# Splitting the per-chunk store of scanned rows to the DRAM state table into eight partial stores on the scalar queue

A Trainium2 kernel in raw Bass, reviewed for correctness before it was run.

## The reference

~~~python
import numpy as np
import jax
import jax.numpy as jnp
def _softmax(x, axis=-1):
    return jax.nn.softmax(x, axis=axis)
def _gelu(x):
    return jax.nn.gelu(x, approximate=True)
def _silu(x):
    return jax.nn.silu(x)
def _sigmoid(x):
    return jax.nn.sigmoid(x)
def _layernorm(x, axis=-1, eps=1e-05):
    m = jnp.mean(x, axis=axis, keepdims=True)
    v = jnp.var(x, axis=axis, keepdims=True)
    return (x - m) / jnp.sqrt(v + eps)
def _scatter_add(tgt, idx, src, axis=0):
    return tgt.at[idx].add(src)
def _segment_sum(src, seg, n):
    return jax.ops.segment_sum(src, seg, n)
kernel_name = 'mk_gnn_preln_d1_gnn_r8_719f78'
def setup_inputs(seed: int=0):
    np.random.seed(seed)
    _w = jnp.asarray
    def _rec_inputs():
        import jax
        import jax.numpy as jnp
        _gk = jax.random.key(seed)
        x = -0.000202 + 1 * jax.random.normal(jax.random.fold_in(_gk, 1), (12500, 128), jnp.float32)
        _s = jax.random.randint(jax.random.fold_in(_gk, 2), (100000,), 0, 12500, jnp.int32)
        _d = jax.random.randint(jax.random.fold_in(_gk, 3), (100000,), 0, 12500, jnp.int32)
        _loop = jnp.arange(12500, dtype=jnp.int32)
        src = jnp.concatenate([_s, _d, _loop])
        dst = jnp.concatenate([_d, _s, _loop])
        _o = jnp.argsort(dst, stable=True)
        src = src[_o]
        dst = dst[_o]
        edge_attr_128 = -8.513e-05 + 0.999844 * jax.random.normal(jax.random.fold_in(_gk, 12), (212500, 128), jnp.float32)
        edge_weight1 = jax.random.uniform(jax.random.fold_in(_gk, 13), (212500, 1), jnp.float32, 0.0, 0.999998)
        return (x, src, dst, edge_attr_128, edge_weight1)
    x, src, dst, edge_attr_128, edge_weight1 = _rec_inputs()
    def _L0_gnn_setup():
        import jax, jax.numpy as jnp
        import numpy as np
        import math
        NUM_HEADS = 8
        HEAD_DIM = 16
        SCALE = 1.0 / math.sqrt(HEAD_DIM)
        def _segment_softmax(logits, seg, num):
            m = jax.ops.segment_max(logits, seg, num_segments=num)
            m = jax.lax.stop_gradient(jnp.where(jnp.isfinite(m), m, 0.0))
            e = jnp.exp(logits - m[seg])
            den = jax.ops.segment_sum(e, seg, num_segments=num)
            den = jnp.where(den == 0, 1.0, den)
            return e / den[seg]
        key = jax.random.key(seed)
        ks = jax.random.split(key, 9)
        N, E, F = (6250, 80000, 128)
        node_h = jax.random.normal(ks[0], (N, F), jnp.float32)
        edge_h = jax.random.normal(ks[1], (E, F), jnp.float32)
        distance = jax.random.uniform(ks[2], (E, 1), jnp.float32, minval=0.1, maxval=1.0)
        src = jax.random.randint(ks[3], (E,), 0, N, jnp.int32)
        dst = jax.random.randint(ks[4], (E,), 0, N, jnp.int32)
        def lin(k):
            kw, kb = jax.random.split(k)
            W = jax.random.normal(kw, (F, F), jnp.float32) / math.sqrt(F)
            b = jax.random.normal(kb, (F,), jnp.float32) * 0.02
            return (W, b)
        Wq, bq = lin(ks[5])
        Wk, bk = lin(ks[6])
        Wv, bv = lin(ks[7])
        Wo, bo = lin(ks[8])
        lam = jnp.array(1.0, jnp.float32)
        return dict(node_h=node_h, edge_h=edge_h, distance=distance, Wq=Wq, bq=bq, Wk=Wk, bk=bk, Wv=Wv, bv=bv, Wo=Wo, bo=bo, lam=lam, src=src, dst=dst)
    _L0_gnn_all = _L0_gnn_setup()
    _L0_gnn_in = {k: v for k, v in _L0_gnn_all.items() if k in ('Wq', 'bq', 'Wk', 'bk', 'Wv', 'bv', 'Wo', 'bo', 'lam')}
    del _L0_gnn_all
    return {'x': x, 'src': src, 'dst': dst, 'edge_attr_128': edge_attr_128, 'edge_weight1': edge_weight1, 'L0_gnn_Wq': _L0_gnn_in['Wq'], 'L0_gnn_bq': _L0_gnn_in['bq'], 'L0_gnn_Wk': _L0_gnn_in['Wk'], 'L0_gnn_bk': _L0_gnn_in['bk'], 'L0_gnn_Wv': _L0_gnn_in['Wv'], 'L0_gnn_bv': _L0_gnn_in['bv'], 'L0_gnn_Wo': _L0_gnn_in['Wo'], 'L0_gnn_bo': _L0_gnn_in['bo'], 'L0_gnn_lam': _L0_gnn_in['lam']}
def reference(x, src, dst, edge_attr_128, edge_weight1, L0_gnn_Wq, L0_gnn_bq, L0_gnn_Wk, L0_gnn_bk, L0_gnn_Wv, L0_gnn_bv, L0_gnn_Wo, L0_gnn_bo, L0_gnn_lam):
    import jax
    import jax.numpy as jnp
    def _L0_gnn_ref(node_h, edge_h, distance, Wq, bq, Wk, bk, Wv, bv, Wo, bo, lam, src, dst):
        import jax, jax.numpy as jnp
        import numpy as np
        import math
        NUM_HEADS = 8
        HEAD_DIM = 16
        SCALE = 1.0 / math.sqrt(HEAD_DIM)
        def _segment_softmax(logits, seg, num):
            m = jax.ops.segment_max(logits, seg, num_segments=num)
            m = jax.lax.stop_gradient(jnp.where(jnp.isfinite(m), m, 0.0))
            e = jnp.exp(logits - m[seg])
            den = jax.ops.segment_sum(e, seg, num_segments=num)
            den = jnp.where(den == 0, 1.0, den)
            return e / den[seg]
        N = node_h.shape[0]
        q = (node_h @ Wq.T + bq).reshape(N, NUM_HEADS, HEAD_DIM)
        k = (edge_h @ Wk.T + bk).reshape(-1, NUM_HEADS, HEAD_DIM)
        v = (node_h @ Wv.T + bv).reshape(N, NUM_HEADS, HEAD_DIM)
        qs, qd = (q[src], q[dst])
        in_m = jnp.sum(qs * k, axis=-1)
        out_m = jnp.sum(qd * k, axis=-1)
        diag_m = jnp.sum(qs * qd, axis=-1)
        att = jnp.power(distance, lam)
        score = (_segment_softmax(in_m * SCALE, dst, N) + _segment_softmax(out_m * SCALE, dst, N) + _segment_softmax(diag_m * SCALE, dst, N)) * att
        h = jax.ops.segment_sum(score[..., None] * v[dst], dst, num_segments=N)
        h = h.reshape(N, NUM_HEADS * HEAD_DIM)
        out = h @ Wo.T + bo
        return jax.nn.leaky_relu(out, negative_slope=0.1)
    h = jnp.maximum(_layernorm(x, axis=-1), 0.0)
    x = x + _L0_gnn_ref(h, edge_attr_128, edge_weight1, L0_gnn_Wq, L0_gnn_bq, L0_gnn_Wk, L0_gnn_bk, L0_gnn_Wv, L0_gnn_bv, L0_gnn_Wo, L0_gnn_bo, L0_gnn_lam, src, dst)
    return x
_drawn_inputs = setup_inputs
def setup_inputs(seed=0):
    import zlib
    import numpy as np
    out = dict(_drawn_inputs(seed))
    spreads = {}
    factors = {'L0_gnn_bq': 40.855, 'L0_gnn_bk': 64.0, 'L0_gnn_bv': 3.508, 'L0_gnn_bo': 5.336}
    for name, (base, spread) in spreads.items():
        noise = np.random.default_rng([zlib.crc32(name.encode()), seed]).standard_normal(out[name].shape)
        drawn = base * np.exp(spread * noise) if base else spread * noise
        out[name] = jnp.asarray(drawn.astype(out[name].dtype))
    for name, factor in factors.items():
        out[name] = (out[name] * factor).astype(out[name].dtype)
    return out
~~~

## The kernel before

This version passed the check below.

Parts that the change does not touch are left out, as marked.

~~~python
from contextlib import ExitStack
import concourse.bass as bass
from concourse import mybir
ALU = mybir.AluOpType
ACT = mybir.ActivationFunctionType
AX_X = mybir.AxisListType.X
F32 = mybir.dt.float32
I32 = mybir.dt.int32
BF16 = mybir.dt.bfloat16
P = 128
N, E, F = 12500, 212500, 128
H, D = 8, 16
SCALE = 1.0 / D ** 0.5
EPS = 1e-5
SLOPE = 0.1
NT = -(-N // P)
NPAD = P * NT
HALF = NT // 14
NSTEP = NT // HALF
NCH = -(-E // (P * P))
T = NCH * P
EPAD = P * T
SUP = 16
NSUP = P // SUP
GRP = 4
NG = SUP // GRP
CH = 3 * H
CPS = CH // NSUP
W1 = P + 1
ROW = 3 * CH
BIG = 2.0 ** 100
NN = NT + 1
NCOL = NCH * NSUP
LB = 11
NB = NN // LB
TINY = 2.0 ** -63
assert NCOL >= NN and NB * LB == NN and NB % 2
def need(eng, sem, n):
    if not isinstance(n, int) or n > 0:
        eng.wait_ge(sem, n)
def gnn_kernel(nc, x, idx, dst_rows, dst_prev, dst_first, ea, dist, wqvT, bqv, wkT, bk, woT, bo, lam, ident_in,
               iota_in, square_in, out):
    q_tab = nc.dram_tensor("q_tab", (NPAD + P, F), F32, kind="Internal").ap()
    near_tab = nc.dram_tensor("near_tab", (3, EPAD), BF16, kind="Internal").ap()
    v_tab = nc.dram_tensor("v_tab", (NPAD, F), F32, kind="Internal").ap()
    state = nc.dram_tensor("state", (EPAD, ROW), F32, kind="Internal").ap()
# ... lines 47 to 49 left out
    out_v = out.rearrange("(p t) f -> p (t f)", p=P)
    state_v = state.rearrange("(p t) r -> p (t r)", p=P)
    with ExitStack() as ctx:
        def sb(name, shape, dt=F32):
            return ctx.enter_context(nc.sbuf_tensor(name, shape, dt))
        def sem(name):
            return ctx.enter_context(nc.semaphore(name))
# ... lines 57 to 61 left out
        first_f = sb("first_f", [P, T])
        nid = sb("nid", [P, NCOL + 1])
        nidh = sb("nidh", [P, NCOL])
        pen = sb("pen", [P, T], BF16)
        att = sb("att", [P, T])
# ... lines 67 to 71 left out
        node_pass(nc, locals())
        rows = sb("rows", [P, 2, P, ROW])
        edge_pass(nc, locals(), rows)
        finish_runs(nc, locals(), rows)
        out_pass(nc, locals())
def node_pass(nc, env):
# ... lines 78 to 82 left out
    NLOAD = 9
    with ExitStack() as ctx:
        def sb(name, shape, dt=F32):
            return ctx.enter_context(nc.sbuf_tensor(name, shape, dt))
        def psum(name, shape):
            return ctx.enter_context(nc.psum_tensor(name, shape, F32))
        def sem(name):
            return ctx.enter_context(nc.semaphore(name))
# ... lines 91 to 156 left out
        def _(sp):
# ... lines 158 to 169 left out
            def step_pair(w):
                for b in range(2):
                    k = 2 * w + b
                    need(sp, h_ready, k - 1)
                    sp.dma_start(xs[:, b, :, :], x_v[:, bass.ds(k * HALF * F, HALF * F)]).then_inc(x_in[b], 16)
            def store_pair(w):
                for b in range(2):
                    k = 2 * w + b
                    sp.wait_ge(qv_copied, k + 1)
                    sp.dma_start(q_v[:, bass.ds(k * HALF * F, HALF * F)], qs[:, b, :, :]).then_inc(q_out[b], 16)
                    sp.dma_start(v_v[:, bass.ds(k * HALF * F, HALF * F)], vs[:, b, :, :]).then_inc(q_out[b], 16)
            step_pair(0)
            with sp.Fori(1, NSTEP // 2) as w:
                step_pair(w)
                store_pair(w - 1)
# ... lines 185 to 201 left out
        def _(act):
# ... lines 203 to 212 left out
            act.wait_ge(made, 2)
            with act.Fori(0, NSTEP // 2) as w:
                for b in range(2):
                    node_step(2 * w + b, b)
# ... lines 217 to 221 left out
        def _(pe):
            def node_step(k, b):
                pe.wait_ge(h_ready, k + 1)
                need(pe, hT_copied, k)
                for j in range(HALF):
                    t = nc.tensor.transpose(hT_ps[:, j, :], hb[:, b, j, :], ident[:, :])
                t.then_inc(hT_ready, 1)
                pe.wait_ge(hT_copied, k + 1)
                need(pe, qv_copied, k)
                for j in range(HALF):
                    m = nc.tensor.matmul(qv_ps[:, j, :], hT[:, b, j, :], wqv_sb[:, :], start=True, stop=True)
# ... lines 233 to 235 left out
            node_step(1, 1)
            with pe.Fori(1, NSTEP // 2) as w:
                for b in range(2):
                    node_step(2 * w + b, b)
        @block.vector
        def _(dve):
# ... lines 242 to 260 left out
            def take_qv(k, w, b):
                dve.wait_ge(qv_ready, k + 1)
                need(dve, q_out[b], 32 * w)
                for o, c0 in ((qs, 0), (vs, F)):
                    c = nc.vector.tensor_tensor(o[:, b, :, :], qv_ps[:, 0:HALF, c0:c0 + F],
# ... lines 266 to 275 left out
            dve.wait_ge(consts, 16 * NLOAD)
            nc.vector.tensor_scalar(nidh[:, :], nid[:, 0:NCOL], 0.5, None, ALU.add).then_inc(step, 1)
            dve.wait_ge(dst_in, 32)
            nc.vector.tensor_copy(dst_f[:, :], dst_i[:, 0, :]).then_inc(step, 1)
# ... lines 280 to 297 left out
            nc.vector.scalar_tensor_tensor(out=whole_pen[:, :], in0=nfirst[:, 2:3], scalar=BIG, in1=cont_pen[:, :],
                                           op0=ALU.mult, op1=ALU.add).then_inc(step, 1)
            nc.vector.tensor_tensor(nfirst[:, 3:4], nfirst[:, 0:1], nid[:, NCOL:NCOL + 1], ALU.add).then_inc(step, 1)
            dve.wait_ge(step, 14)
            nc.vector.tensor_copy(fix_i[:, :], nfirst[:, 3:4]).then_inc(step, 1)
            pair(0)
            with dve.Fori(1, NSTEP // 2) as w:
                pair(w)
            nc.vector.tensor_copy(bk_parts[:, 0, :], bk_f[:, :]).then_inc(step, 1)
# ... lines 307 to 315 left out
            nc.vector.tensor_tensor(rel[:, :].rearrange("p (c i) -> p c i", i=P),
                                    dst_f[:, :].rearrange("p (c i) -> p c i", i=P),
                                    dst_f[:, ::P].unsqueeze(2).to_broadcast([P, NCH, P]), ALU.subtract
                                    ).then_inc(step, 1)
            dve.wait_ge(step, 20)
# ... lines 321 to 335 left out
def edge_pass(nc, env, rows):
    ident, wk_sb, bk3_sb, ones3_sb, square_sb, first_f, nid, nidh = (env[k] for k in (
        "ident", "wk_sb", "bk3_sb", "ones3_sb", "square_sb", "first_f", "nid", "nidh"))
    pen, att, last_i, has = (env[k] for k in ("pen", "att", "last_i", "has"))
    q_tab, idx, ea, state_v, near_tab, dst_rows = (env[k] for k in (
        "q_tab", "idx", "ea", "state_v", "near_tab", "dst_rows"))
    dst_first = env["dst_first"]
    near_v = near_tab.rearrange("j (p t) -> j p t", p=P)
    with ExitStack() as ctx:
        def sb(name, shape, dt=F32):
            return ctx.enter_context(nc.sbuf_tensor(name, shape, dt))
        def psum(name, shape):
            return ctx.enter_context(nc.psum_tensor(name, shape, F32))
        def sem(name):
            return ctx.enter_context(nc.semaphore(name))
        ea_sb = sb("ea_sb", [P, 2, SUP * P])
        bases = sb("bases", [1, 2, P], I32)
        idx_sb = sb("idx_sb", [P, 2, SUP], I32)
        near_sb = sb("near_sb", [5, 2, SUP * P], BF16)
        window = sb("window", [P, NG, GRP, F])
        onehot = sb("onehot", [P, 2, GRP * P])
# ... lines 357 to 365 left out
        sign_out = sb("sign_out", [P, T], BF16)
        signs = sb("signs", [P, NCOL])
        tile_f = sb("tile_f", [P, NN])
        tile_i = sb("tile_i", [P, NN], I32)
# ... lines 370 to 398 left out
        sums_ready = sem("sums_ready")
        rows_ready = sem("rows_ready")
        rows_out = sem("rows_out")
        ones_ready = sem("ones_ready")
        pool_turns = sem("pool_turns1")
# ... lines 404 to 408 left out
        le_ready = sem("le_ready")
        print("SBUF left", nc.sbuf_bytes_remaining() if callable(nc.sbuf_bytes_remaining) else nc.sbuf_bytes_remaining)
        block = ctx.enter_context(nc.Block())
        def over_chunks(eng, pair):
            for c in range(3):
                pair(c, 0)
                with eng.Fori(1, NSUP // 2) as h:
                    pair(c, h)
            with eng.Fori(3, NCH) as c:
                pair(c, 0)
                with eng.Fori(1, NSUP // 2) as h:
                    pair(c, h)
        def scanned(c, h, b):
            if isinstance(c, int) and isinstance(h, int) and (c - 1) * NSUP + 2 * h + b < 1:
                return None
            return None if isinstance(c, int) and c == 0 else (c - 1) * NSUP + 2 * h + b - 1
        @block.sync
        def _(sp):
            def load_bases(c):
                sp.dma_start(bases[0:1, bass.ds(c % 2, 1), :].rearrange("p a n -> p (a n)"),
                             dst_first[:, bass.ds(c * P, P)]).then_inc(bases_in, 16)
            def pair(c, h):
                if isinstance(h, int):
                    sp.wait_ge(bases_in, 16 * (c + 1))
                    if not isinstance(c, int) or c > 0:
                        load_bases(c + 1)
                for b in range(2):
                    u = c * NSUP + 2 * h + b
                    need(sp, prods_ready, NG * (u - 1))
                    sp.dma_start(idx_sb[:, b, :], idx[bass.ds(u, 1), :, :].rearrange("a p n -> (a p) n")
                                 ).then_inc(idx_in[b], 16)
                    sp.dma_start(near_sb[0:3, b, :].rearrange("j (r i) -> j r i", r=SUP),
                                 near_v[:, bass.ds((2 * h + b) * SUP, SUP), bass.ds(c * P, P)]
                                 ).then_inc(near_in[b], 16)
                    sp.dma_start(ea_sb[:, b, :], ea[bass.ds(u, 1), :, :].rearrange("a p n -> (a p) n")
                                 ).then_inc(ea_in[b], 16)
                    for g in range(NG):
                        _, base = nc.values_load_multi_w_load_instructions(
                            bases[0:1, bass.ds(c % 2, 1), bass.ds((2 * h + b) * SUP + g * GRP, GRP)].rearrange(
                                "p a n -> p (a n)"), engines=(mybir.EngineType.SP,),
                            min_val=0, max_val=N, skip_runtime_bounds_check_because="dst is a node's number")
                        need(sp, prods_ready, NG * (u - 1) + g + 1)
                        for j in range(GRP):
                            sp.dma_start(window[:, g, j, :], q_tab[bass.ds(base[j], P), :]
                                         ).then_inc(window_in[g], 16)
            sp.wait_ge(ones_ready, 1)
# ... lines 455 to 457 left out
            over_chunks(sp, pair)
            sp.wait_ge(bases_in, 16 * (NCH + 1))
        @block.gpsimd
        def _(pool):
            def pair(c, h):
                for b in range(2):
                    w = c * (NSUP // 2) + h
                    u = 2 * w + b
                    pool.wait_ge(idx_in[b], 16 * (w + 1))
                    for g in range(NG):
                        need(pool, prods_ready, NG * (u - 1) + g + 1)
                        pool.sem_inc(pool_turns, 1)
                        for j in range(GRP):
# ... lines 471 to 476 left out
            def batch(m, b):
                pool.wait_ge(batch_ready, m + 1)
                pool.sem_inc(pool_turns, 1)
                for j in range(LB):
                    pool.indirect_dma_start(out=rows_i[:, b, j * P:(j + 1) * P], out_offset=None, in_=dst_rows,
                                            in_offset=bass.IndirectOffsetOnAxis(ap=tile_b[:, b, j:j + 1], axis=0)
                                            ).then_inc(rows_in[b], 16)
            with pool.Fori(0, NB // 2) as m:
                batch(2 * m, 0)
                batch(2 * m + 1, 1)
            batch(NB - 1, 0)
        @block.tensor
        def _(pe):
            def squares(n, w, b, g):
                if g == 0:
                    pe.wait_ge(near_in[b], 16 * (w + 1))
                need(pe, onehot_ready, n - 1)
                nc.tensor.matmul(sq_ps[:, g % 2, :], square_sb[:, :], near_sb[:, b, g * GRP * P:(g + 1) * GRP * P],
                                 start=True, stop=True).then_inc(squares_ready, 1)
            def keys(n, w, b, g):
                if g == 0:
                    pe.wait_ge(ea_in[b], 16 * (w + 1))
                need(pe, prods_ready, n - 1)
                nc.tensor.matmul(k_ps[:, g % 2, :], ones3_sb[:, :], bk3_sb[:, :], start=True, stop=False,
                                 skip_group_check=True)
                for j in range(GRP):
                    t = g * GRP + j
                    m = nc.tensor.matmul(k_ps[:, g % 2, j * F:(j + 1) * F], ea_sb[:, b, t * P:(t + 1) * P],
                                         wk_sb[:, :], start=False, stop=True, skip_group_check=True)
                m.then_inc(k_ready, 1)
            def pick(n, u, g):
                pe.wait_ge(window_in[g], 16 * GRP * (u + 1))
                need(pe, qd_copied, n - 1)
                pe.wait_ge(onehot_ready, n + 1)
                for j in range(GRP):
                    m = nc.tensor.matmul(qd_ps[:, g % 2, j * F:(j + 1) * F], onehot[:, g % 2, j * P:(j + 1) * P],
                                         window[:, g, j, :], start=True, stop=True)
                m.then_inc(qd_ready, 1)
            def turn(v):
                pe.wait_ge(staged_ready, v + 1)
                for j in range(CPS):
                    t = nc.tensor.transpose(t_ps[:, j, :], staged[:, j, :], ident[:, :])
                t.then_inc(turned, 1)
            def pair(c, h):
                for b in range(2):
                    w = c * (NSUP // 2) + h
                    u = 2 * w + b
                    n = NG * u
                    squares(n, w, b, 0)
                    for g in range(NG):
                        if g + 1 < NG:
                            squares(n + g + 1, w, b, g + 1)
                        keys(n + g, w, b, g)
                        pick(n + g, u, g)
                        if g == 0 and scanned(c, h, b) is not None:
                            turn(scanned(c, h, b))
            over_chunks(pe, pair)
            with pe.Fori(NCOL - NSUP - 1, NCOL) as v:
                turn(v)
        @block.scalar
        def _(act):
            def pick_mask(n, g):
                act.wait_ge(squares_ready, n + 1)
                need(act, qd_ready, n - 1)
                nc.scalar.activation(onehot[:, g % 2, :], sq_ps[:, g % 2, :], ACT.Relu, bias=1.0, scale=-1.0
                                     ).then_inc(onehot_ready, 1)
            def take_qd(n, u, g):
                act.wait_ge(qd_ready, n + 1)
                need(act, prods_ready, n - NG + 1)
                nc.scalar.copy(qpair[:, g, 1, :], qd_ps[:, g % 2, :]).then_inc(qd_copied, 1)
            def count_tiles(u):
                need(act, signs_ready, u)
                nc.scalar.activation(sign_out[:, :], first_f[:, :], ACT.Sign, bias=nidh[:, bass.ds(u, 1)],
                                     scale=-1.0, accum_out=signs[:, bass.ds(u, 1)]).then_inc(signs_ready, 1)
            def stage(v):
                c, s = v // NSUP, v % NSUP
                act.wait_ge(logits_ready, NG * NSUP * (c + 1))
                nc.scalar.copy(staged[:, :, :],
                               logits[:, bass.ds(c % 2, 1), bass.ds(s * CPS, CPS), :].rearrange(
                                   "p a c i -> p (a c) i")).then_inc(staged_ready, 1)
                nc.scalar.copy(pen3[:, :, 1:W1],
                               pen[:, None, bass.ds(c * P, P)].to_broadcast([P, CPS, P]))
                act.wait_ge(rows_ready, v + 1)
                nc.scalar.copy(terms[:, 1:4, :, 0:1].rearrange("p k c o -> p k (c o)"),
                               rows[:, bass.ds((c + 1) % 2, 1), P - 1, :].rearrange("p a (k c) -> p (a k) c", k=3)[
                                   :, :, bass.ds(s * CPS, CPS)])
            def take_turned(v):
                act.wait_ge(turned, v + 1)
                nc.scalar.copy(terms[:, 1, :, 1:W1], t_ps[:, 0:CPS, :]).then_inc(terms_ready, 1)
            def exps(v):
                act.wait_ge(diffs_ready, v + 1)
                nc.scalar.activation(terms[:, 0:3:2, :, 1:W1], diffs[:, :, :, :], ACT.Exp, scale=SCALE
                                     ).then_inc(exps_ready, 1)
            def take_sums(v):
                c, s = v // NSUP, v % NSUP
                act.wait_ge(sums_ready, v + 1)
                nc.scalar.copy(
                    rows[:, bass.ds(c % 2, 1), :, :].rearrange("p a i (k c) -> p (a k) c i", k=3)[
                        :, :, bass.ds(s * CPS, CPS), :],
                    sums[:, :, :, 1:W1]).then_inc(rows_ready, 1)
            def pair(c, h):
                for b in range(2):
                    u = c * NSUP + 2 * h + b
                    v = scanned(c, h, b)
                    n = NG * u
                    pick_mask(n, 0)
                    pick_mask(n + 1, 1)
                    if v is not None:
                        stage(v)
                    take_qd(n, u, 0)
                    if v is not None:
                        take_turned(v)
                    pick_mask(n + 2, 2)
                    take_qd(n + 1, u, 1)
                    if v is not None:
                        exps(v)
                    pick_mask(n + 3, 3)
                    take_qd(n + 2, u, 2)
                    count_tiles(u)
                    take_qd(n + 3, u, 3)
                    if v is not None:
                        take_sums(v)
                        if isinstance(h, int) and b == 0:
                            store(c - 2)
            def store(c):
                act.wait_ge(rows_ready, NSUP * (c + 1) + 1)
                need(act, rows_out, 16 * c)
                act.dma_start(state_v[:, bass.ds(c * P * ROW, P * ROW)],
                              rows[:, bass.ds(c % 2, 1), :, :].rearrange("p a i r -> p (a i r)")
                              ).then_inc(rows_out, 16)
            def unit(v):
                stage(v)
                take_turned(v)
                exps(v)
                take_sums(v)
            act.wait_ge(ones_ready, 3)
            over_chunks(act, pair)
            unit(NCOL - NSUP - 1)
            store(NCH - 2)
            with act.Fori(NCOL - NSUP, NCOL) as v:
                unit(v)
            store(NCH - 1)
            act.wait_ge(rows_out, 16 * NCH)
        @block.vector
        def _(dve):
            nc.vector.memset(near_sb[:, :, :], 1.0).then_inc(ones_ready, 1)
            nc.vector.memset(rows[:, 1, P - 1, 0:CH], -BIG)
            nc.vector.memset(rows[:, 1, P - 1, CH:ROW], 0.0).then_inc(rows_ready, 1)
            nc.vector.memset(pen3[:, :, 0:1], -BIG).then_inc(ones_ready, 1)
            nc.vector.memset(terms[:, 0, :, 0:1], 0.0).then_inc(ones_ready, 1)
            def products(c, h, b, g):
                u = c * NSUP + 2 * h + b
                n = NG * u + g
                dve.wait_ge(q_in[g], 16 * GRP * (u + 1))
                need(dve, logits_ready, n - 1)
                dve.wait_ge(k_ready, n + 1)
                dve.wait_ge(qd_copied, n + 1)
                nc.vector.tensor_tensor(prod[:, g % 2, 0:2, :],
                                        k_ps[:, g % 2, :].unsqueeze(1).to_broadcast([P, 2, GRP * F]),
                                        qpair[:, g, :, :], ALU.mult)
                nc.vector.tensor_tensor(prod[:, g % 2, 2, :], qpair[:, g, 0, :], qpair[:, g, 1, :], ALU.mult
                                        ).then_inc(prods_ready, 1)
            def logits_of(c, h, b, g):
                dve.wait_ge(prods_ready, NG * (c * NSUP + 2 * h + b) + g + 1)
                if isinstance(h, int) and h + b + g == 0 and (not isinstance(c, int) or c > 1):
                    dve.wait_ge(staged_ready, NSUP * (c - 1))
                o = logits[:, bass.ds(c % 2, 1), :, bass.ds((2 * h + b) * SUP + g * GRP, GRP)].rearrange(
                    "p o (a c) r -> p (o a) r c", a=3)
                nc.vector.tensor_reduce(o, prod[:, g % 2, :, :].rearrange("p a (r c d) -> p a r c d", r=GRP, d=D),
                                        AX_X, ALU.add).then_inc(logits_ready, 1)
            def running_max(v):
                dve.wait_ge(rows_ready, v + 1)
                dve.wait_ge(terms_ready, v + 1)
                nc.vector.tensor_tensor_scan(sums[:, 0, :, :].rearrange("p c i -> p (c i)"),
                                             pen3[:, :, :].rearrange("p c i -> p (c i)"),
                                             terms[:, 1, :, :].rearrange("p c i -> p (c i)"), -BIG, ALU.add, ALU.max
                                             ).then_inc(max_ready, 1)
                dve.wait_ge(max_ready, v + 1)
                nc.vector.tensor_tensor(shifted[:, :, :], sums[:, 0, :, 0:P], pen3[:, :, 1:W1], ALU.add
                                        ).then_inc(shift_ready, 1)
                nc.vector.tensor_tensor(diffs[:, 1, :, :], terms[:, 1, :, 1:W1], sums[:, 0, :, 1:W1], ALU.subtract)
                dve.wait_ge(shift_ready, v + 1)
                nc.vector.tensor_tensor(diffs[:, 0, :, :], shifted[:, :, :], sums[:, 0, :, 1:W1], ALU.subtract
                                        ).then_inc(diffs_ready, 1)
            def running_sums(v):
                dve.wait_ge(exps_ready, v + 1)
                nc.vector.tensor_tensor(terms[:, 3, :, 1:W1], terms[:, 2, :, 1:W1],
                                        att[:, None, bass.ds(v // NSUP * P, P)].to_broadcast([P, CPS, P]), ALU.mult
                                        ).then_inc(weighted_ready, 1)
                dve.wait_ge(weighted_ready, v + 1)
                for k in (1, 2):
                    s = nc.vector.tensor_tensor_scan(sums[:, k, :, :].rearrange("p c i -> p (c i)"),
                                                     terms[:, 0, :, :].rearrange("p c i -> p (c i)"),
                                                     terms[:, k + 1, :, :].rearrange("p c i -> p (c i)"), 0.0,
                                                     ALU.mult, ALU.add)
                s.then_inc(sums_ready, 1)
            def pair(c, h):
                for b in range(2):
                    v = scanned(c, h, b)
                    for g in range(NG):
                        products(c, h, b, g)
                        if g > 0:
                            logits_of(c, h, b, g - 1)
                        elif b > 0:
                            logits_of(c, h, b - 1, NG - 1)
                        if v is not None and g == 0:
                            running_max(v)
                        if v is not None and g == 2:
                            running_sums(v)
                logits_of(c, h, 1, NG - 1)
            over_chunks(dve, pair)
            dve.wait_ge(signs_ready, NCOL)
            nc.vector.tensor_scalar(last_f[:, :], signs[:, 0:NN], 0.5, T // 2 - 1.0, ALU.mult, ALU.add
                                    ).then_inc(step, 1)
            dve.wait_ge(step, 1)
            nc.vector.tensor_scalar(tile_f[:, :], last_f[:, :], 0.0, None, ALU.max).then_inc(step, 1)
            dve.wait_ge(step, 2)
            nc.vector.tensor_copy(tile_i[:, :], tile_f[:, :]).then_inc(step, 1)
            dve.wait_ge(step, 3)
            def hand_over(m, b):
                nc.vector.tensor_copy(tile_b[:, b, :], tile_i[:, bass.ds(m * LB, LB)]).then_inc(batch_ready, 1)
            hand_over(0, 0)
            hand_over(1, 1)
            with dve.Fori(NCOL - NSUP - 1, NCOL) as v:
                running_max(v)
                running_sums(v)
            le = prod[:, 0, 0:3, :].rearrange("p a n -> p (a n)")[:, 0:LB * P].rearrange("p (l i) -> p l i", i=P)
            def count(m, b, done):
                dve.wait_ge(rows_in[b], done)
                need(dve, rows_used, m)
                nc.vector.tensor_tensor(le, rows_i[:, b, :].rearrange("p (l i) -> p l i", i=P),
                                        nid[:, bass.ds(m * LB, LB)].unsqueeze(2).to_broadcast([P, LB, P]), ALU.is_le
                                        ).then_inc(le_ready, 1)
                dve.wait_ge(le_ready, m + 1)
                nc.vector.tensor_reduce(cnt[:, bass.ds(m * LB, LB)], le, AX_X, ALU.add).then_inc(rows_used, 1)
            def two_counts(m):
                for b in range(2):
                    count(2 * m + b, b, 16 * LB * (m + 1))
                    hand_over(2 * m + b + 2, b)
            dve.wait_ge(logits_ready, NG * NCOL)
            two_counts(0)
            with dve.Fori(1, NB // 2 - 1) as m:
                two_counts(m)
            count(NB - 3, 0, 16 * LB * (NB // 2))
# ... lines 721 to 729 left out
def finish_runs(nc, env, rows):
    ident, fix_i, whole_pen, cont_pen, state = (env[k] for k in (
        "ident", "fix_i", "whole_pen", "cont_pen", "state"))
    with ExitStack() as ctx:
        def sb(name, shape, dt=F32):
            return ctx.enter_context(nc.sbuf_tensor(name, shape, dt))
        def psum(name, shape):
            return ctx.enter_context(nc.psum_tensor(name, shape, F32))
        def sem(name):
            return ctx.enter_context(nc.semaphore(name))
# ... lines 740 to 750 left out
        cfac = sb("cfac", [P, 2, CH])
        part = sb("part", [P, 2, 2, CH])
        fixed = sb("fixed", [P, 3, CH])
        ends_ps = psum("ends_ps", [P, 2, 4, P])
# ... lines 755 to 779 left out
        def _(pe):
            for k in range(3):
                nc.tensor.transpose(ends_ps[0:CH, 0, k, :], rows[:, (NCH - 1) % 2, P - 1, k * CH:(k + 1) * CH], ident[:, :])
            pe.wait_ge(pens_ready, 2)
            nc.tensor.transpose(ends_ps[0:CH, 1, 0, :], pens[:, 0, :], ident[:, :])
# ... lines 785 to 796 left out
        def _(dve):
# ... lines 798 to 836 left out
            for k in range(2):
                nc.vector.tensor_tensor(part[:, k, 0, :], carry[:, 1 + k, :], cfac[:, 0, :], ALU.mult)
                m = nc.vector.tensor_tensor(part[:, k, 1, :], fix[:, 1 + k, :], cfac[:, 1, :], ALU.mult)
            m.then_inc(dve_step, 1)
            dve.wait_ge(dve_step, 8)
            nc.vector.tensor_copy(fixed[:, 0, :], best[:, :])
            nc.vector.tensor_tensor(fixed[:, 1:3, :], part[:, :, 0, :], part[:, :, 1, :], ALU.add
                                    ).then_inc(fixed_ready, 1)
def out_pass(nc, env):
    ident, last_i, has, state, x_v, v_v, out_v = (env[k] for k in (
        "ident", "last_i", "has", "state", "x_v", "v_v", "out_v"))
    with ExitStack() as ctx:
        def sb(name, shape, dt=F32):
            return ctx.enter_context(nc.sbuf_tensor(name, shape, dt))
        def psum(name, shape):
            return ctx.enter_context(nc.psum_tensor(name, shape, F32))
        def sem(name):
            return ctx.enter_context(nc.semaphore(name))
# ... lines 855 to 887 left out
        def _(sp):
            def load(w):
                for b in range(2):
                    k = 2 * w + b
                    need(sp, res_ready, k - 1)
                    sp.dma_start(xs[:, b, :, :], x_v[:, bass.ds(k * HALF * F, HALF * F)]).then_inc(in_sem[b], 16)
                    sp.dma_start(vs[:, b, :, :], v_v[:, bass.ds(k * HALF * F, HALF * F)]).then_inc(in_sem[b], 16)
            sp.dma_start(wo_sb[:, :], env["woT"]).then_inc(wo_in, 16)
            sp.dma_start(bo_sb[:, :], env["bo"].to_broadcast([P, F])).then_inc(wo_in, 16)
            load(0)
            with sp.Fori(1, NSTEP // 2) as w:
                load(w)
        @block.gpsimd
        def _(pool):
            with pool.Fori(0, NSTEP // 2) as w:
                for b in range(2):
                    pool.wait_ge(batch_ready, 2 * w + b + 1)
# ... lines 905 to 911 left out
        def _(pe):
# ... lines 913 to 917 left out
            def project(k, b):
                pe.wait_ge(hvT_copied, k + 1)
                need(pe, z_step, k - 1)
                for j in range(HALF):
                    m = nc.tensor.matmul(z_ps[:, b, j, :], hvT[:, b, j, :], wo_sb[:, :], start=True, stop=True)
# ... lines 923 to 927 left out
            project(1, 1)
            with pe.Fori(1, NSTEP // 2) as w:
                for b in range(2):
                    turn(2 * w + b, b)
                    project(2 * w + b, b)
        @block.scalar
        def _(act):
            def copy(k, b):
                act.wait_ge(hvT_ready, k + 1)
                nc.scalar.copy(hvT[:, b, :, :], hT_ps[:, b, 0:HALF, :]).then_inc(hvT_copied, 1)
            def store(k, b):
                act.wait_ge(res_ready, k + 1)
                act.dma_start(out_v[:, bass.ds(k * HALF * F, HALF * F)], res[:, b, :, :]).then_inc(res_out[b], 16)
            copy(0, 0)
            copy(1, 1)
            store(0, 0)
            with act.Fori(1, NSTEP // 2) as w:
                copy(2 * w, 0)
                store(2 * w - 1, 1)
                copy(2 * w + 1, 1)
                store(2 * w, 0)
            store(NSTEP - 1, 1)
            for b in range(2):
                act.wait_ge(res_out[b], 16 * (NSTEP // 2))
        @block.vector
        def _(dve):
            def hand_over(k, b):
                nc.vector.tensor_copy(last_b[:, b, :], last_i[:, bass.ds(k * HALF + 1, HALF)]
                                      ).then_inc(batch_ready, 1)
            def scores(k, w, b):
# ... lines 958 to 966 left out
                nc.vector.tensor_tensor(score_m[:, :, :], score[:, :, :],
                                        has[:, bass.ds(k * HALF, HALF)].unsqueeze(2).to_broadcast([P, HALF, H]),
                                        ALU.mult).then_inc(step[3], 1)
                dve.wait_ge(step[3], k + 1)
# ... lines 971 to 976 left out
            def finish(k, w, b):
# ... lines 978 to 983 left out
                dve.wait_ge(y_step, k + 1)
                need(dve, res_out[b], 16 * w)
                nc.vector.tensor_tensor(res[:, b, :, :], y[:, :, :], xs[:, b, :, :], ALU.add).then_inc(res_ready, 1)
            dve.wait_ge(wo_in, 32)
# ... lines 988 to 993 left out
            finish(0, 0, 0)
            with dve.Fori(1, NSTEP // 2 - 1) as w:
                scores(2 * w, w, 0)
                hand_over(2 * w + 2, 0)
# ... lines 998 to 1006 left out
def kernel(**inputs):
    import ml_dtypes
    import numpy as np
    import concourse.bacc as bacc
    from concourse.bass_utils import run_bass_kernel_spmd
    def padded(a, rows, value):
        tail = np.full((rows - a.shape[0],) + a.shape[1:], value, a.dtype)
        return np.concatenate([a, tail])
    g = {k: np.asarray(v) for k, v in inputs.items()}
# ... lines 1016 to 1019 left out
    def by_tile(a):
        return a.reshape(NSUP, SUP, NCH, P).transpose(2, 0, 3, 1).reshape(NCH * NSUP, P, SUP)
    ea = padded(g["edge_attr_128"], EPAD, 0).reshape(NSUP, SUP, NCH, P, F).transpose(2, 0, 4, 1, 3)
    arrays = {
        "x": padded(g["x"], NPAD, 0),
        "idx": by_tile(src),
        "dst_rows": dst.reshape(P * NCH, P),
        "dst_prev": before.reshape(P, T),
        "dst_first": padded(dst[::P].reshape(P, NCH).T.reshape(NCH * P), (NCH + 2) * P, N).reshape(1, (NCH + 2) * P),
        "ea": ea.reshape(NCH * NSUP, F, SUP * P),
        "dist": padded(g["edge_weight1"], EPAD, 1).reshape(P, T),
        "wqvT": np.concatenate([g["L0_gnn_Wq"].T, g["L0_gnn_Wv"].T], axis=1),
# ... lines 1032 to 1037 left out
        "ident": np.eye(P, dtype=np.float32),
        "iota": np.concatenate([np.arange(P)[:, None] * NT + np.arange(-1, NCOL - 1)[None, :],
                                np.arange(P)[:, None] * T - 1], axis=1).astype(np.float32),
        "square": np.stack([one, one, -2 * one * at, at * at // 256 * 256, at * at % 256]).astype(ml_dtypes.bfloat16),
# ... lines 1042 to 1044 left out
    for name, a in arrays.items():
        a = np.ascontiguousarray(a)
        feeds[f"in_{name}"] = a
        args.append(nc.dram_tensor(f"in_{name}", a.shape, mybir.dt.from_np(a.dtype), kind="ExternalInput").ap())
    args.append(nc.dram_tensor("out_0", (NPAD, F), F32, kind="ExternalOutput").ap())
# ... lines 1050 to 1053 left out
~~~

## The change

The edge pass keeps two chunk buffers in `rows` and used to write each finished chunk to `state` with one large DMA. The new version writes a finished chunk in eight pieces of 16 rows each, one after each unit of the following chunk, so that the traffic is spread evenly over the loop. A wait on `rows_out` before `take_sums` keeps a buffer from being overwritten while it is still being stored. The last chunk has no successor and is stored whole at the end.

~~~diff
--- before.py
+++ after.py
@@ -594,30 +594,36 @@
                     take_qd(n + 2, u, 2)
                     count_tiles(u)
                     take_qd(n + 3, u, 3)
                     if v is not None:
-                        take_sums(v)
-                        if isinstance(h, int) and b == 0:
-                            store(c - 2)
-            def store(c):
+                        if not isinstance(c, int) or c > 2 or (c == 2 and (not isinstance(h, int) or b > 0)):
+                            need(act, rows_out, 16 * (v - NSUP))
+                            take_sums(v)
+                            store(v - NSUP)
+                        else:
+                            take_sums(v)
+            def store(m):
+                c, part = m // NSUP, m % NSUP
                 act.wait_ge(rows_ready, NSUP * (c + 1) + 1)
-                need(act, rows_out, 16 * c)
-                act.dma_start(state_v[:, bass.ds(c * P * ROW, P * ROW)],
-                              rows[:, bass.ds(c % 2, 1), :, :].rearrange("p a i r -> p (a i r)")
+                act.dma_start(state_v[:, bass.ds((c * P + part * SUP) * ROW, SUP * ROW)],
+                              rows[:, bass.ds(c % 2, 1), bass.ds(part * SUP, SUP), :].rearrange("p a i r -> p (a i r)")
                               ).then_inc(rows_out, 16)
             def unit(v):
                 stage(v)
                 take_turned(v)
                 exps(v)
+                act.wait_ge(rows_out, 16 * (v - NSUP))
                 take_sums(v)
             act.wait_ge(ones_ready, 3)
             over_chunks(act, pair)
-            unit(NCOL - NSUP - 1)
-            store(NCH - 2)
-            with act.Fori(NCOL - NSUP, NCOL) as v:
+            with act.Fori(NCOL - NSUP - 1, NCOL) as v:
                 unit(v)
-            store(NCH - 1)
-            act.wait_ge(rows_out, 16 * NCH)
+                store(v - NSUP)
+            act.wait_ge(rows_ready, NCOL + 1)
+            act.wait_ge(rows_out, 16 * (NCOL - NSUP))
+            act.dma_start(state_v[:, (NCH - 1) * P * ROW:NCH * P * ROW],
+                          rows[:, (NCH - 1) % 2, :, :].rearrange("p i r -> p (i r)")).then_inc(rows_out, 16)
+            act.wait_ge(rows_out, 16 * (NCOL - NSUP + 1))
         @block.vector
         def _(dve):
             nc.vector.memset(near_sb[:, :, :], 1.0).then_inc(ones_ready, 1)
             nc.vector.memset(rows[:, 1, P - 1, 0:CH], -BIG)
~~~

## The check

The check is the build for the chip, then a run in the instruction-level simulator with its race detector on. The run must end, and the outputs must be finite and agree with the reference within bounds. The ways it can end:

A. it passes
B. a data race: two accesses to the same memory (SBUF, PSUM or DRAM) that nothing orders, a PSUM bank conflict among them
C. a semaphore race: a wait that different increments can meet, or an increment or clear that is not ordered with a wait and can change what the wait sees
D. deadlock or hang: instructions wait on each other for ever, whether the build finds the cycle, the simulator stops, or the run times out
E. NaN or inf turns up in an output or on the way
F. wrong values: finite, but they differ from the reference by more than the check allows
G. a read of memory that was never written or still holds another tile's data, or an access out of bounds
H. the build refuses the kernel: no space, an operand or instruction that the hardware rules do not allow, or a check of the builder such as low-precision accumulation
I. the chip stops the program with an error

## The review, before the run

Constants: NCH = 13, NSUP = 8, NCOL = 104, SUP = 16, ROW = 72. `rows` is [128, 2, 128, 72]. Unit v writes three channels of each of the three kinds, over all 128 rows, of buffer `(v // 8) % 2`. A row is complete only when all eight units of its chunk are done.

**Overwriting a buffer still being stored (highest risk).** `take_sums(v)` touches every row of its buffer, so all eight pieces of chunk c-2 must have landed before unit 8c.
- Piece m is issued after unit v = m + 8, so chunk c-2 (m = 8c-16 to 8c-9) is issued during units 8c-8 to 8c-1.
- At v = 8c, `need(act, rows_out, 16 * (v - NSUP))` asks for 16·(8c-8), which is every store up to m = 8c-9. That is exactly enough.
- In the tail, v = 96 waits for 16·88, so chunk 10 has left buffer 0 before chunk 12 enters it.

**Storing an incomplete chunk.** `store` waits for `rows_ready >= NSUP * (c + 1) + 1`, where the 1 comes from the DVE memset. This covers all eight units of chunk c. With m = v - 8 the value is 8·(v // 8) + 1, at most v + 1. `stage(v)` already waited for v + 1, so ACT cannot block itself here.

**Semaphore ambiguity on `rows_out`.** Before store m is issued, ACT waits for 16·m, so at most one store is in flight. Increments from two DMAs cannot together satisfy a wait. The final store also waits for 16·96 first and then for 16·97, which matches 96 pieces plus one whole chunk.

**Start of the sequence.** The unrolled trips are c = 0, 1, 2.
- c = 1 gives v = 0 to 6.
- c = 2, h = 0, b = 0 gives v = 7. All of these take the plain branch.
- c = 2, h = 0, b = 1 gives v = 8 and `store(0)`; its wait value is the integer 0 and is skipped.
- With a register h ≥ 1, v - 8 = 2h + b - 1 ≥ 1, so no quotient or remainder of a negative number arises.
- With a register c, `not isinstance(c, int)` holds and v - 8 ≥ 7.

**End of the sequence.** `over_chunks` ends at v = 94, having issued m = 0 to 86. The loop from 95 to 103 issues m = 87 to 95, which completes chunks 10 and 11. Chunk 12 follows as one DMA from buffer `(NCH - 1) % 2` = 0, after `rows_ready >= 105`. Every chunk is stored once. PE and DVE already run their tail loops over 95 to 103.

**Addresses.** The destination `(c * P + part * SUP) * ROW` with width `SUP * ROW` matches `(p t) r -> p (t r)` with t = 128c + 16·part + i. The largest piece ends at row 1536 of 1664. The source ends at row 128 of its buffer. Both sides are [128, 1152] fp32.

**Rearrange.** `"p a i r -> p (a i r)"` now merges a size-1 axis whose stride no longer equals the extent of the inner axes. The earlier version already does this with `bases[...]` and `logits[...]`, each with two dynamic slices, so it should build.

**The carry read.** `stage` reads row P-1 of the previous chunk's buffer while a store may be reading it. Both are reads. That buffer is next written by the following chunk's units, behind the `rows_out` wait for the store and behind `stage`'s `rows_ready` wait, which covers the previous unit's `take_sums` and so the carry read before it.

**Deadlock.** The new waits depend only on DMAs already issued by ACT. DVE's `running_max` waits for `rows_ready`, which may come later but does come. Every visible use of `rows_out` is in the scalar block.

**Exit.** ACT leaves the block only after 16·97, so `finish_runs` and `out_pass` see a complete `state`. SBUF and PSUM use, dtypes and arithmetic are unchanged.

The place that deserves the least trust is the branch choosing between plain `take_sums` and the storing path, together with register expressions such as `m // NSUP` in DMA addresses. `stage` already uses the same operators on v, and the enumeration above leaves no gap.

Chances: A 93%, B 2%, C 1%, D 1%, E 0.3%, F 1%, G 0.5%, H 1%, I 0.2%.

Forecast: A.

## The result

The version passed the check.

## An earlier try

An earlier version of this change failed with a data race:

~~~text
RaceCondition: Single-core race (core 0)
WRITE(rows) without proper synchronization with prior op READ(rows) that updates rows_out to 128, but this WRITE only waited on rows_out >= 112. The prior op is SDMA packets on HWDGE queue of Activation (qActDynamicHW) engines 0,1,2,3,4,5,6,7,8,9,10,11,12,13,14,15 (#7 on engine 0).
Prior Instruction I-6364 : ACT DMACopy out=[dt.float32@state_set:R[Activation_tmp_6352][[119808, 128], [1, 1152]], R64[Activation_bcreg1_lo:Activation_bcreg1_hi]] in=[dt.float32@rows_set:R[Activation_tmp_6362][[18432, 128], [1, 1152]], R64[Activation_bcreg1_lo:Activation_bcreg1_hi]] queue=qActDynamicHW mode=Copy oob_is_err=True cce_op=AluOpType.bypass single_packet=False ant_dge_precooked=True  update:S[rows_out]+=16
Current Instruction I-6455 : ACT TensorCopy out=[dt.float32@rows_set:R[Activation_tmp_6460][[18432, 128], [24, 3], [1, 3], [72, 128]]] in=[dt.float32@sums_set+1:[[1161, 128], [129, 9], [1, 128]]]  update:S[rows_ready]++1
Prior Instruction Traceback:
  File
~~~

From that version to this one:

~~~diff
--- before.py
+++ after.py
@@ -589,32 +589,35 @@
                     pick_mask(n + 2, 2)
                     take_qd(n + 1, u, 1)
                     if v is not None:
                         exps(v)
                     pick_mask(n + 3, 3)
                     take_qd(n + 2, u, 2)
                     count_tiles(u)
                     take_qd(n + 3, u, 3)
                     if v is not None:
-                        take_sums(v)
                         if not isinstance(c, int) or c > 2 or (c == 2 and (not isinstance(h, int) or b > 0)):
+                            need(act, rows_out, 16 * (v - NSUP))
+                            take_sums(v)
                             store(v - NSUP)
+                        else:
+                            take_sums(v)
             def store(m):
                 c, part = m // NSUP, m % NSUP
                 act.wait_ge(rows_ready, NSUP * (c + 1) + 1)
-                need(act, rows_out, 16 * m)
                 act.dma_start(state_v[:, bass.ds((c * P + part * SUP) * ROW, SUP * ROW)],
                               rows[:, bass.ds(c % 2, 1), bass.ds(part * SUP, SUP), :].rearrange("p a i r -> p (a i r)")
                               ).then_inc(rows_out, 16)
             def unit(v):
                 stage(v)
                 take_turned(v)
                 exps(v)
+                act.wait_ge(rows_out, 16 * (v - NSUP))
                 take_sums(v)
             act.wait_ge(ones_ready, 3)
             over_chunks(act, pair)
             with act.Fori(NCOL - NSUP - 1, NCOL) as v:
                 unit(v)
                 store(v - NSUP)
             act.wait_ge(rows_ready, NCOL + 1)
             act.wait_ge(rows_out, 16 * (NCOL - NSUP))
             act.dma_start(state_v[:, (NCH - 1) * P * ROW:NCH * P * ROW],
~~~

## Which parts matter

Each of these was run through the same check:

- the change without its part at lines 598 to 605 (from `take_sums(v)`) of the kernel before: was refused by the build ("IndexError: For AP AP { tensor: Py(0x7fe3d9bf7a60), offset: Int(0), ap: BoxedI64Pairs([[119808, 128], [1, 119808]]), const_val: None, runtime_checks: RuntimeChecks(None), dep_tracking_offset: None }, index DynSlice(start=RuntimeValue(val=BinaryOp(left=RuntimeValue(val=BinaryOp(left=RuntimeValue(val=BinaryOp(left=RuntimeValue(val=RegisterHandles(handles=(RegisterHandle(name="Activation_Activation___fori_6657_i_snap_6660", engine=Activation),)), min_val=95, max_val=103, guaranteed_mod_val=0, out_of_modulus=1), right=RuntimeValue(val=-8, min_val=-8, max_val")
- the change without its part at lines 611 to 611 (from `take_sums(v)`) of the kernel before: failed with a data race ("RaceCondition: Single-core race (core 0) / WRITE(rows) without proper synchronization with prior op READ(rows) that updates rows_out to 1392, but this WRITE only waited on rows_out >= 1376. The prior op is SDMA packets on HWDGE queue of Activation (qActDynamicHW) engines 0,1,2,3,4,5,6,7,8,9,10,11,12,13,14,15 (#86 on engine 0). / Prior Instruction I-6795 : ACT DMACopy out=[dt.float32@state_set:R[Activation_tmp_6781][[119808, 128], [1, 1152]], R64[Activation_bcreg1_lo:Activation_bcreg1_hi]] in=[dt.float32@rows_set:R[Activation_tmp_6793][[18432, 128], [1, 1")
- the change without its part at lines 614 to 619 (from `unit(NCOL - NSUP - 1)`) of the kernel before: failed with a data race ("RaceCondition: Single-core race (core 0) / READ(rows) without proper synchronization with prior op WRITE(rows) which is Activation instruction #1727, but this READ is only synchronized with Activation instructions through #1726. The current op is SDMA packets on HWDGE queue of Activation (qActDynamicHW) engines 0,1,2,3,4,5,6,7,8,9,10,11,12,13,14,15 (#87 on engine 0). / Prior Instruction I-6811 : ACT TensorCopy wait:S[sums_ready]>=96 out=[dt.float32@rows_set+9237:[[18432, 128], [24, 3], [1, 3], [72, 128]]] in=[dt.float32@sums_set+1:[[1161, 128], [129, 9],")

## Why

Three orderings carry this change. They decide when a half of `rows` may be overwritten, when a chunk may be stored, and how the tail closes the sequence. A failed earlier try and one left-out run test the overwrite wait directly; a second left-out run shows a store whose wait was too low because a caller passed the wrong kind of number.

**Overwriting a buffer that a store still reads.** Unit v calls `take_sums(v)`, which writes three channels of each kind over all 128 rows of buffer `(v // 8) % 2`. Piece m is issued by `store(v - NSUP)` right after unit v = m + 8. Chunk c-2 is therefore still being read by a piece issued at the end of unit 8c-1, and unit 8c overwrites that buffer.

The line `need(act, rows_out, 16 * (v - NSUP))` now stands before `take_sums(v)`. At v = 16 it asks for 128, which is all eight pieces of chunk 0.

The earlier try had its wait inside `store(m)`, as `need(act, rows_out, 16 * m)`, after `take_sums`. The tool reported a read of `rows` that updates `rows_out` to 128, against a write that "only waited on rows_out >= 112". Those numbers are piece 7 (m = 7) and the wait taken just before issuing it. The first unit that re-enters buffer 0 is v = 16. The value 16 * m is the one that the new wait asks for in the same unit, since m = v - 8. It stood after `take_sums(v)`, too late for the overwrite.

**The same wait in the tail.** `unit(v)` covers v = 95 to 103, and its own wait is `act.wait_ge(rows_out, 16 * (v - NSUP))`. Without that line the run raced: the prior read raises `rows_out` to 1392 and the write had waited only for 1376. 1392 is 16·87, that is piece 86, which reads chunk 10 in buffer 0. 1376 is 16·86, the wait of v = 94, the last step of `over_chunks`. By the addresses, the first tail unit to write buffer 0 is v = 96. The printed text stops before the current instruction, so this trip is counted, not shown.

**Storing a complete chunk.** Each row gets its columns from eight units, so a piece may leave only after all of them. `act.wait_ge(rows_ready, NSUP * (c + 1) + 1)` counts the vector memset once and `take_sums` eight times per chunk, with c taken from `m // NSUP`.

The run that kept the old tail called `store(NCH - 2)` on the new function. There 11 is a piece number: c becomes 1 and the wait becomes 17, long since met. The piece reads buffer 1 just after unit 95 wrote it. The tool named that write by `wait:S[sums_ready]>=96` and offset 9237, which is 9216 + 21: buffer 1, channel 21, unit 95. Issuing on the same engine did not order the DMA behind the copy; this code relies on the semaphore value for that.

**Argument units.** The run without the new `pair` branch and `store` body was refused with an IndexError on the [128, 119808] view. There the tail passed a piece number to a function that still took a chunk number. It shows that the parts must change together and says nothing about the waits.

**Counts.** `over_chunks` issues pieces 0 to 86 and the tail issues 87 to 95. The whole last chunk waits for `rows_ready` 105 and for 16·96, and the exit waits for 16·97. Each piece waits for all earlier ones, so no two stores share `rows_out` in flight.

**Not settled.** The overwrite hazard needs the wait only where a unit enters a new chunk. At other v it also holds ACT until the previous piece lands. A version waiting once per chunk was not run. No run shown measures whether the split is faster.

## On a chip

The pass gives no timing: each piece is 589,824 bytes, below the 1 MiB that the Trainium skill's page "DMA: Bandwidth & Descriptors" advises per DMA, and ACT waits for each one to land before the next `take_sums`. The same page says that only the full count of 16 means all data has landed and that two DMAs in flight on one semaphore can fill each other's count; the code avoids this by keeping one store in flight. No chip run is shown.

## The review in hindsight

The forecast was right. The deciding step was "At v = 8c, `need(act, rows_out, 16 * (v - NSUP))` asks for 16·(8c-8), which is every store up to m = 8c-9." The earlier try confirms it: it had 112 where 128 was needed at v = 16.

The tail step, "v = 96 waits for 16·88", fits the run without that wait: the write had waited for 1376, which is two pieces short of the 1408 needed at v = 96, and the tool named the first of the two, piece 86 (1392). The run with the old tail shows that a store whose `rows_ready` wait is too low races with a copy into the same buffer; it does not test the count of eight units by itself.

One real weakness is the place named as least trusted, the branch with its register expressions. The only build refusal shown came from mixing chunk numbers and piece numbers. The run with the old tail raced through the same mixing. One left-out run and the earlier try failed for want of the `rows_out` wait instead, so the position of that wait before `take_sums` was the tighter spot. The review had already headed that spot "highest risk" and worked it out correctly.

## What to carry to other kernels

When one large store is split into pieces issued over several steps, recount the wait that guards the overwrite: it must cover the last piece and stand before the write, not before the next store. A wait placed at the issue of piece m covers only the pieces before m, and here that was 16 short. Repeat the count for unrolled heads and tail loops, and change every caller when an argument turns from a chunk number into a piece number. A DMA issued by the engine that has just written its source still needs a wait that covers that write, at the right value, or an explicit drain.
